# A change to a kernel

A Trainium2 kernel in raw Bass. Each change is traced through the code before it is run; then its result is given, and at the end why.

## The inputs

From the reference program:

~~~python
kernel_name = 'mk_adaln_d1_jaxref_r4_392f64'
~~~

The reference program's inputs, by name, type and shape:

~~~text
L0_attn_x: float32 [8, 512, 256]
L0_attn_gamma_h: float32 [256]
L0_attn_wq_h: float32 [256, 512]
L0_attn_wkv_h: float32 [256, 1024]
L0_attn_wo_h: float32 [512, 256]
L0_attn_ln_g: float32 [256]
L0_attn_ln_b: float32 [256]
L0_attn_wqkv_l: float32 [256, 1536]
L0_attn_wo_l: float32 [512, 256]
L0_attn_rt_q: float32 [256]
L0_attn_rt_kv: float32 [256]
L0_ffn_W_fc: float32 [1024, 256]
L0_ffn_W_proj: float32 [256, 1024]
L0_c: float32 [8, 256]
L0_wmod: float32 [256, 1536]
~~~

## The kernel

This version passes the check below. Parts that the changes do not touch are left out, as marked.

~~~python
from contextlib import ExitStack
import numpy as np
import concourse.bass as bass
from concourse import mybir
F32 = mybir.dt.float32
F32R = mybir.dt.float32r
BF16 = mybir.dt.bfloat16
I32 = mybir.dt.int32
ALU = mybir.AluOpType
ACT = mybir.ActivationFunctionType
AX = mybir.AxisListType
P = 128
B, N, D = 8, 512, 256
H, DH = 8, 64
INNER = H * DH
W = 64
SEL = 256
F = 4 * D
STEPS = 5
T = N // P
KD = D // P
PAIRS = H // 2
NW = N // W
FT = F // P
WF_HIGH = 3 * KD
LOW_PARTS = 3 * KD + 1
LIGHT = PAIRS * T
HEAVY = PAIRS * (SEL // P)
# ... lines 29 to 35 stand in the diff
    2: [("HT", 1), ("Q", 2)],
    3: [("HV", 1)],
    4: [("K", 2)],
    5: [("Q", 3)],
    6: [("K", 3)],
    7: [("HV", 0), ("Z3", 0), ("Z3", 1)],
    8: [("FC", 0), ("FC", 1)],
    9: [("HQ", 0), ("FC", 2), ("YA", 0)],
    10: [("FC", 3), ("YA", 1), ("SR", 0)],
    11: [("FC", 4), ("YA", 2)],
    12: [("FC", 5), ("YA", 3), ("HK", 0)],
    13: [("RK", 0), ("FC", 6), ("YA", 4), ("SR", 1)],
    14: [("FC", 7), ("YA", 5)],
    15: [("YA", 6), ("ZT", 0)],
    16: [("YA", 7), ("ZT", 1), ("RK", 1)],
# ... lines 51 to 60 left out
FIRST_WEIGHTS = [u for units in FIRST_UNITS.values() for u in units]
MLP_UNITS = ("HO", "Z3", "FC", "YA")
NEXT_UNITS = ("ZT", "SR", "RK", "NQ", "NK", "NV")
PROJECTED_AHEAD = [("NQ", 1), ("NK", 1), ("NV", 0), ("NV", 1), ("NV", 2)]
def slot_units(slot, first, last):
    units = [u for u in SLOT_UNITS[slot]
             if not (first and u[0] in MLP_UNITS) and not (last and u[0] in NEXT_UNITS)]
    return units + FIRST_UNITS.get(slot, []) if first else units
def iteration_units(first, last):
    return [u for s in range(SLOTS) for u in slot_units(s, first, last)]
SEGMENTS = {
    "setup": [("SC", 0), ("MB", 0), ("MC", 0)] + [("MR", i) for i in range(3)],
    "start": [("ZT", 0), ("ZT", 1), ("SR", 0), ("NQ", 0), ("NK", 0), ("RK", 0), ("NV", 0), ("SR", 1), ("NV", 1),
              ("NQ", 1), ("NV", 2), ("RK", 1), ("NK", 1)],
    "first": iteration_units(True, False),
# ... lines 76 to 104 left out
    bank, before = i % BANKS, i // BANKS
# ... lines 106 to 109 left out
    if segment == "loop":
        return bank, b * USES["loop"][bank] + (before - USES["loop"][bank])
    return bank, before
def chunk_tokens(segment, i):
    if segment == "tail":
        half, f = divmod(i, FT)
        return f, slice(half * N // 2, (half + 1) * N // 2)
    return i, slice(0, N)
def norm_tokens(segment, i):
    half, k = divmod(i, KD)
    tiles = half_tiles(half if segment == "tail" else None)
# ... lines 121 to 131 stand in the diff
                       w_fc, w_proj, c, wmod, out):
    with ExitStack() as ctx:
        def sb(name, shape, dt=F32):
            return ctx.enter_context(nc.sbuf_tensor(name, shape, dt))
        def sem(name):
            return ctx.enter_context(nc.semaphore(name))
        mod_rows = nc.dram_tensor("mod_rows", [B, 4 * D], F32, kind="Internal").ap()
        sorted_rows = [nc.dram_tensor(f"sorted_rows{r}", [N, D], F32, kind="Internal").ap() for r in range(2)]
        routed_out = nc.dram_tensor("routed_out", [N, D], F32, kind="Internal").ap()
        ident = sb("ident", [P, P])
        ones_bf = sb("ones_bf", [P, 2], BF16)
# ... lines 143 to 153 left out
        wprojT = [sb(f"wprojT{i}", [P, FT, D], F32R) for i in range(2)]
        wo_light = sb("wo_light", [P, PAIRS, D])
        wo_heavy = sb("wo_heavy", [P, PAIRS, D])
        xa = sb("xa", [P, T, D])
        h1 = sb("h1", [P, T, D])
        hn = sb("hn", [P, T, D])
        bn6 = sb("bn6", [P, 3, T, 6])
        mv = sb("mv", [P, 3, T, 2])
        veps = sb("veps", [P, 4, T])
        rstd = sb("rstd", [P, 4, T])
        musq = sb("musq", [P, T])
# ... lines 165 to 172 stand in the diff
        late = sb("late", [P, 1792])
        score_row = late[:, 0:512]
        greater = late[:, 512:1536].bitcast(BF16).rearrange("p (t n) -> p t n", t=T)
        tie = late[:, 1536:1792].bitcast(BF16).rearrange("p (t n) -> p t n", t=T)
        qT = sb("qT", [P, 2, N])
        kT = sb("kT", [P, 2, N])
        v = sb("v", [P, T, INNER])
        v_r = sb("v_r", [P, SEL // P, INNER])
        probs = sb("probs", [P, T + 1, 2 * SEL])
        probsT = sb("probsT", [P, 512])
        row_min = sb("row_min", [P, 3, 2])
        row_sum = sb("row_sum", [P, 3, 2])
        row_inv = sb("row_inv", [P, 3, 2])
        loT = sb("loT", [P, PAIRS, N])
# ... lines 187 to 189 left out
        qT_r = qT[:, :, :].rearrange("p a (c n) -> p (a c) n", c=2)
        kT_r = kT[:, :, :].rearrange("p a (c n) -> p (a c) n", c=2)
# ... lines 192 to 198 left out
        h2T = xT
        hT = [sb(f"hT{i}", [P, 2, KD, SEL], F32R) for i in range(2)]
        hid = sb("hid", [P, 3, N])
        hid_parts = [sb(f"hid_parts{i}", [P, 2, N], F32R) for i in range(2)]
# ... lines 203 to 206 left out
        membrane = sb("membrane", [P, 2, 2 * D])
        raw_wmod = [loT[:, 0:3, :].rearrange("p t n -> p (t n)"), late[:, 0:1536]]
        raw_wqkv = [hid[:, :, :].rearrange("p t n -> p (t n)"),
                    probs[:, 0:3, :].rearrange("p a n -> p (a n)")]
        raw_wq = loT[:, 2:4, :]
        raw_wkv = [hid[:, 0:2, :].rearrange("p t n -> p (t n)"), v_r[:, :, :].rearrange("p t n -> p (t n)")]
        raw_wfc = [x2[:, :, :], spikes[:, :, :].rearrange("p a n -> p (a n)").rearrange("p (t d) -> p t d", t=T)]
        raw_wproj = [membrane[:, :, :].rearrange("p a n -> p (a n)"), lx[:, :, :].rearrange("p a n -> p (a n)")]
        silu = hn[0:B, 0:3, :]
        siluT = sb("siluT", [P, KD, B])
        silu_first = h1[:, 0, :].rearrange("p (k n) -> p k n", k=KD)
# ... lines 218 to 232 stand in the diff
        small_loaded = sem("small_loaded")
        c_loaded = sem("c_loaded")
        wmod_norm_loaded = sem("wmod_norm_loaded")
        wmod_rest_loaded = sem("wmod_rest_loaded")
        wqkv_loaded = sem("wqkv_loaded")
        wr_loaded = sem("wr_loaded")
        wmlp_loaded = sem("wmlp_loaded")
        wo_loaded = sem("wo_loaded")
        exp_c = sem("exp_c")
        setup_chain = sem("setup_chain")
        silu_ready = sem("silu_ready")
# ... lines 244 to 247 left out
        scores_ready = sem("scores_ready")
        min_ready = sem("min_ready")
        exp_ready = sem("exp_ready")
# ... lines 251 to 253 left out
        pT_copied = sem("pT_copied")
        oT_ready = sem("oT_ready")
        oT_copied = sem("oT_copied")
# ... lines 257 to 309 left out
        def mlp_weight(part, unit):
            kind, i = unit
            if kind == "WF":
                return wfcT[part][:, i // 2, (i % 2) * 512:(i % 2 + 1) * 512]
            return wprojT[part][:, 2 * i:2 * i + 2, :].rearrange("p a n -> p (a n)")
# ... lines 315 to 318 left out
        def square_low(eng, segment, b, i):
            _, cols = chunk_tokens(segment, i)
            low, count = low_made_of(segment, b, i)
            squared, square = (hid_squared, hid_square[:, cols]) if low is hid_low else \
                (tail_squared, hid_square[:, N // 2:N])
            if segment == "tail" and i % 2 == 0:
                square = hid_square[:, 0:N // 2]
# ... lines 326 to 330 left out
            eng.tensor_tensor(square, hid_relu[:, i % 2, cols], hid_relu[:, i % 2, cols],
# ... lines 332 to 334 left out
            eng.tensor_tensor(hid_parts[1][:, i % 2, cols], square, hid_parts[0][:, i % 2, cols].bitcast(F32),
                              ALU.subtract).then_inc(low, 1)
        def final(eng, n, half):
# ... lines 338 to 343 left out
            eng.tensor_tensor(sp2, sp2, x2[:, 2 * half:2 * half + 2, :], ALU.add).then_inc(final_ready, 1)
        def seal_waits(eng):
            eng.sem_inc(waits_passed, 1)
        block = ctx.enter_context(nc.Block())
        @block.sync
        def _(sp):
# ... lines 350 to 353 left out
            load_wmod(slice(0, 2 * D), wmod_norm_loaded)
# ... lines 355 to 357 left out
            for i, a in enumerate((rt_q, rt_kv)):
                sp.dma_start(router[:, i, :], a.partition_broadcast(P)).then_inc(small_loaded, 16)
            load_wmod(slice(2 * D, 6 * D), wmod_rest_loaded)
            sp.dma_start(raw_wkv[1], wkv_h[P:2 * P, :]).then_inc(wr_loaded, 16)
            sp.wait_ge(zeros_made, 1)
            sp.dma_start(routed_out[0:SEL, :].rearrange("(p r) d -> p (r d)", p=P),
                         probs[:, T, :]).then_inc(zero_rows_stored, 16)
# ... lines 365 to 379 left out
            def mod_row(n, first, last):
                row = mod_rows[n:n + 1, first * D:last * D] if isinstance(n, int) else \
                    mod_rows[bass.ds(n, 1), first * D:last * D]
                return row.rearrange("a n -> (a n)").partition_broadcast(P)
            def batch(t, n):
                a = t[n:n + 1] if isinstance(n, int) else t[bass.ds(n, 1)]
                return a.rearrange("a (t p) d -> p (a t) d", p=P)
            def load_sorted(segment, n):
# ... lines 388 to 391 left out
                for r in range(2):
                    sp.dma_start(routed[:, r, :, :], sorted_rows[r][N - SEL:N, :].rearrange(
# ... lines 394 to 398 left out
            def store_ho(segment, b):
# ... lines 400 to 402 left out
                sp.dma_start(routed_out[N - SEL:N, :].rearrange("(t p) d -> p t d", p=P),
                             ho).then_inc(ho_stored, 16)
            def iteration(segment, b, first=False, last=False):
# ... lines 406 to 411 left out
                if not first:
# ... lines 413 to 416 left out
                if not first:
# ... lines 418 to 423 left out
                if not first:
# ... lines 425 to 427 left out
            iteration("first", 0, first=True)
# ... lines 429 to 438 left out
        def _(pool):
            pool.memset(ident[:, :], 0.0).then_inc(consts_made, 1)
# ... lines 441 to 444 left out
            pool.affine_select(out=ident[:, :], in_=ident[:, :], compare_op=ALU.not_equal, fill=1.0, base=0,
                               pattern=[[-1, P]], channel_multiplier=1).then_inc(consts_made, 1)
            pool.affine_select(out=later[:, :], in_=later[:, :], compare_op=ALU.is_gt, fill=0.0, base=0,
                               pattern=[[1, P]], channel_multiplier=-1).then_inc(consts_made, 1)
            pool.memset(veps[:, :, :], 1.0).then_inc(final_ready, 1)
            pool.memset(probs[:, T - 1:T + 1, :], 0.0).then_inc(zeros_made, 1)
            pool.wait_ge(consts_made, 6)
            pool.wait_ge(final_ready, 1)
            def rstd_of(i, chain, count, tiles=range(T)):
                ts = slice(tiles.start, tiles.stop)
                pool.tensor_scalar(veps[:, i, ts], mv[:, i, ts, 1], 1e-5, 1.0, ALU.add, ALU.mult).then_inc(chain, 1)
# ... lines 456 to 461 left out
            def rstd2(n):
# ... lines 463 to 467 left out
                pool.tensor_tensor(musq[:, :], musq[:, :], mv[:, 1, :, 1], ALU.add).then_inc(pool_chain, 1)
# ... lines 469 to 482 left out
            def scatter(segment, n, r, t):
                if t == 0:
                    wait_drained(pool, segment, n - 1, ("RK", r))
                    pool.wait_ge(hn_ready, n + 1)
                    if not (isinstance(n, int) and n == 0):
# ... lines 488 to 491 left out
            def save_rank(n):
                if not (isinstance(n, int) and n == 0):
# ... lines 494 to 502 left out
                seal_waits(pool)
                for t in range(T):
                    there = tail_gathered if in_tail and t >= T // 2 else rows_gathered
                    pool.indirect_dma_start(out=gathered[:, t, :], out_offset=None, in_=routed_out,
                                            in_offset=bass.IndirectOffsetOnAxis(ap=rank_kept[:, t:t + 1], axis=0)
                                            ).then_inc(there, 16)
            def rstd3(n, half=None):
                count = n + 1 + (half or 0)
                pool.wait_ge(mv3_ready, count)
                seal_waits(pool)
                rstd_of(2, pool_chain3, count, half_tiles(half)).then_inc(rstd3_ready, 1)
# ... lines 514 to 521 stand in the diff
                pool.wait_ge(lx_loaded, 16 * b + 16)
                wait_drained(pool, segment, b, ("LO", t))
                pool.tensor_tensor(lx[:, t, :], lx[:, t, :], lg[:, t % 2, :], ALU.add).then_inc(lx_ready, 1)
            def unit(segment, b, u):
                kind, i = u
                if kind == "FC":
                    if segment != "tail" or i % 2 == 0:
                        square_low(pool, segment, b, i)
                elif kind == "ZT":
                    low_part(segment, b, i)
                elif kind == "LO":
                    add_x(segment, b, i)
            def iteration(segment, b, first=False, last=False):
                for s in range(SLOTS):
                    for u in slot_units(s, first, last):
                        unit(segment, b, u)
                    if not first:
# ... lines 539 to 557 left out
                if not first:
# ... lines 559 to 563 left out
            pool.memset(probs[:, 0, :], 0.0).then_inc(zeros_made, 1)
# ... lines 565 to 569 left out
            iteration("first", 0, first=True)
# ... lines 571 to 580 left out
        def _(act):
# ... lines 582 to 585 left out
            act.activation(silu[:, 1, :], silu[:, 0, :], ACT.Exp, scale=-1.0).then_inc(exp_c, 1)
            act.wait_ge(wqkv_loaded, 32)
            for k in range(KD):
                act.activation(wqkv[0][:, k, :], raw_wqkv[k], ACT.Copy).then_inc(high_made, 1)
# ... lines 590 to 593 left out
            def query(segment, b, unit):
                kind, i = unit
                ps, free = drain(segment, b, unit)
                dst = qT_r[:, 2 * i:2 * i + 2, :] if kind == "HQ" else qT[:, i % 2, :]
                src = ps[:, :].rearrange("p (a n) -> p a n", a=2) if kind == "HQ" else ps[:, :]
                act.activation(dst, src, ACT.Copy, scale=-SCALE).then_inc(free, 1)
            def unit(segment, b, u):
                kind, i = u
                if kind in ("Q", "NQ", "HQ"):
                    query(segment, b, u)
                elif kind in ("K", "NK"):
                    ps, free = drain(segment, b, u)
                    act.activation(kT[:, i % 2, :], ps[:, :], ACT.Copy).then_inc(free, 1)
                elif kind == "HK":
                    ps, free = drain(segment, b, u)
                    act.activation(kT_r[:, 2 * i:2 * i + 2, :], ps[:, :].rearrange("p (a n) -> p a n", a=2),
                                   ACT.Copy).then_inc(free, 1)
                elif kind == "ZT":
# ... lines 612 to 617 left out
                    act.activation(full[:, i, :], ps[:, :], ACT.Identity, bias=ln_cols[:, 1, i:i + 1],
                                   scale=ln_cols[:, 0, i:i + 1]).then_inc(free, 1)
                elif kind == "Z3":
# ... lines 621 to 627 left out
                    col = slice(n, n + 1) if isinstance(n, int) else bass.ds(n, 1)
                    k, _, cols = norm_tokens(segment, i)
                    act.activation(full[:, k, cols], ps[:, cols], ACT.Identity, bias=shift_b[:, k, col],
                                   scale=scale_b[:, k, col]).then_inc(free, 1)
                elif kind in ("WF", "WP"):
                    ps, _ = drain(segment, b, u)
                    act.activation(mlp_weight(0, u), ps[:, :], ACT.Copy).then_inc(high_made, 1)
                elif kind == "SR":
# ... lines 636 to 638 left out
                    act.activation(score_row, ps[:, :], ACT.Copy).then_inc(free, 1)
                elif kind == "HT":
                    ps, _ = drain(segment, b, u)
                    for k in range(KD):
                        ins = act.activation(hT[0][:, i, k, :], ps[:, k * SEL:(k + 1) * SEL], ACT.Identity,
                                             scale=gamma_cols[:, 1, k:k + 1])
                    ins.then_inc(hT_high, 1)
                elif kind == "FC":
# ... lines 647 to 652 left out
                    _, cols = chunk_tokens(segment, i)
                    act.activation(hid_relu[:, i % 2, cols], ps[:, cols], ACT.Relu).then_inc(free, 1)
                    wait_drained(act, segment, b, u)
                    if i >= 2 or segment == "tail" or segment == "last":
                        act.wait_ge(hid_used, n - 1)
                    act.activation(hid_parts[0][:, i % 2, cols], hid_relu[:, i % 2, cols],
                                   ACT.Square).then_inc(hid_high, 1)
            def routed_weights(k):
                act.wait_ge(wr_loaded, 48)
                act.activation(wq_r[0][:, k, :], raw_wq[:, k, :], ACT.Copy).then_inc(high_made, 1)
                act.activation(wkv_r[0][:, k, :], raw_wkv[k], ACT.Copy).then_inc(high_made, 1)
            def exp_step(n, s):
                act.wait_ge(min_ready, n + 1)
# ... lines 666 to 691 stand in the diff
                    if first and s in (1, 2):
                        routed_weights(s - 1)
                    if not (first and s == 0):
                        copy_pT(n - 1, (s - 1) % SLOTS)
                    if not (last and s + 2 >= SLOTS):
                        exp_step(n + 2, (s + 2) % SLOTS)
                    for u in slot_units(s, first, last):
                        unit(segment, b, u)
                    if not (last and s + 1 >= SLOTS):
                        normalize(n + 1, (s + 1) % SLOTS)
            for u in SEGMENTS["start"]:
# ... lines 703 to 706 left out
            iteration("first", 0, first=True)
# ... lines 708 to 710 left out
            copy_pT(SLOTS * B - 1, SLOTS - 1)
# ... lines 712 to 714 left out
        def _(pe):
            def fill(segment, b, unit):
                bank, before = bank_use(segment, b, unit)
                if not (isinstance(before, int) and before == 0):
                    pe.wait_ge(drained[bank], before)
                return ps_unit[bank], filled[bank]
            def split_product(ps, w, w_cols, a, a_cols):
                n = 0
                for k in range(KD):
                    for wi, ai in ((0, 0), (0, 1), (1, 0)):
                        ins = pe.matmul(ps, w(wi, k, w_cols), a(ai, k, a_cols), start=(n == 0), stop=(n == 3 * KD - 1))
                        n += 1
                return ins
            def unit(segment, b, u):
# ... lines 729 to 731 left out
                    return
                if segment == "first" and u in (("HV", 0), ("HV", 1)):
                    pe.wait_ge(low_made, LOW_PARTS)
                if segment == "first" and u == ("WF", 0):
                    pe.wait_ge(wmlp_loaded, 64)
                ps, full_bank = fill(segment, b, u)
                if kind in ("Q", "K", "NQ", "NK"):
                    if u == ("NQ", 0):
                        pe.wait_ge(xT_high, 2 * b + 4)
                        pe.wait_ge(xT_low, 2 * b + 4)
                    c0 = (0 if kind in ("Q", "NQ") else INNER) + i * P
# ... lines 743 to 749 stand in the diff
                        pe.wait_ge(sorted_loaded, 32 * b + 32)
                    for k in range(KD):
                        for t in range(2):
                            ins = pe.transpose(ps[:, k * SEL + t * P:k * SEL + t * P + P],
                                               routed[:, i, t, k * P:k * P + P], ident[:, :])
                elif kind in ("HQ", "HK"):
                    r = 0 if kind == "HQ" else 1
                    if i == 0:
                        pe.wait_ge(hT_high, 2 * b + 1 + r)
                        if bank_use(segment, b, u)[0] != bank_use(segment, b, ("HT", r))[0]:
                            wait_drained(pe, segment, b, ("HT", r))
                    w = wq_r if kind == "HQ" else wkv_r
                    for j in range(2):
                        c0 = (2 * i + j) * P
                        ins = split_product(ps[:, j * SEL:(j + 1) * SEL], lambda p, k, cc: w[p][:, k, cc],
                                            slice(c0, c0 + P), lambda p, k, cc: hT[p][:, r, k, cc], slice(0, SEL))
                elif kind == "HV":
                    ins = split_product(ps[:, :], lambda p, k, cc: hT[p][:, 1, k, cc], slice(i * P, i * P + P),
                                        lambda p, k, cc: wkv_r[p][:, k, cc], slice(INNER, 2 * INNER))
                elif kind == "LO":
                    pe.wait_ge(oT_copied, SLOTS * b + LIGHT)
# ... lines 771 to 773 left out
                elif kind == "HO":
                    pe.wait_ge(oT_copied, SLOTS * b)
# ... lines 776 to 778 left out
                elif kind == "ZT":
                    pe.wait_ge(z_ready, b + 2)
                    for t in range(T):
                        ins = pe.transpose(ps[:, t * P:(t + 1) * P], xa[:, t, i * P:(i + 1) * P], ident[:, :])
                elif kind == "Z3":
                    k, tiles, _ = norm_tokens(segment, i)
                    pe.wait_ge(z3_ready, b + (i // KD if segment == "tail" else 0))
                    for t in tiles:
                        ins = pe.transpose(ps[:, t * P:(t + 1) * P], gathered[:, t, k * P:(k + 1) * P], ident[:, :])
                elif kind == "WF":
                    k, g = divmod(i, 2)
                    for t in range(4):
                        ins = pe.transpose(ps[:, t * P:(t + 1) * P], raw_wfc[g][:, t, k * P:(k + 1) * P], ident[:, :])
                elif kind == "WP":
                    for a in range(2):
                        for dt in range(KD):
                            f = 2 * i + a
                            ins = pe.transpose(ps[:, a * D + dt * P:a * D + (dt + 1) * P],
                                               raw_wproj[dt][:, f * P:(f + 1) * P], ident[:, :])
                elif kind == "SR":
                    pe.wait_ge(score_ready, 2 * b + 3 + i)
                    for t in range(T):
                        ins = pe.transpose(ps[:, t * P:(t + 1) * P], score[:, i, t:t + 1].to_broadcast([P, P]),
                                           ident[:, :])
# ... lines 803 to 809 left out
                elif kind == "FC":
# ... lines 811 to 816 left out
                    f, cols = chunk_tokens(segment, i)
                    ins = split_product(ps[:, cols], lambda p, k, cc: wfcT[p][:, k, cc], slice(f * P, f * P + P),
                                        lambda p, k, cc: h2T[p][:, k, cc], cols)
                ins.then_inc(full_bank, 1)
            def project(segment, b, i):
                n = FT * (b - 1) + i
                f, tokens = chunk_tokens(segment, i)
                if i == 0:
                    pe.wait_ge(y_free, 2 * b)
                pe.wait_ge(hid_high, n + 1)
                pe.wait_ge(*low_made_of(segment, b, i))
                for t in range(tokens.start // P, tokens.stop // P):
                    for j, (hi, wi) in enumerate(((0, 0), (0, 1), (1, 0))):
                        ins = pe.matmul(ps_y[t // 2][:, (t % 2) * D:(t % 2 + 1) * D],
                                        hid_parts[hi][:, i % 2, t * P:(t + 1) * P], wprojT[wi][:, f, :],
                                        start=(f == 0 and t % 2 == 0 and j == 0),
# ... lines 833 to 841 stand in the diff
                    p, m = divmod(s, T)
                    if s == 0:
# ... lines 844 to 894 stand in the diff
                    n = SLOTS * b + s
                    if not (last and s + 2 >= SLOTS):
                        scores(segment, b, n + 2, (s + 2) % SLOTS)
                    for u in slot_units(s, first, last):
                        unit(segment, b, u)
                    turn(n, s)
                    if not (first and s == 0):
                        attend(segment, b, n - 1, (s - 1) % SLOTS)
                if not last:
                    wait_drained(pe, segment, b, *PROJECTED_AHEAD)
            pe.wait_ge(consts_made, 6)
            pe.wait_ge(silu_ready, 1)
            ps, full_bank = fill("setup", 0, ("SC", 0))
            for k in range(KD):
                ins = pe.transpose(ps[:, k * B:(k + 1) * B], silu[:, 2, k * P:(k + 1) * P], ident[0:B, 0:B])
# ... lines 910 to 937 left out
            iteration("first", 0, first=True)
# ... lines 939 to 941 left out
            attend("tail", B, SLOTS * B - 1, SLOTS - 1)
# ... lines 943 to 945 left out
        def _(dve):
# ... lines 947 to 960 left out
            def center(n):
                if isinstance(n, int) and n == 0:
# ... lines 963 to 966 left out
                for t in range(T):
                    ins = dve.scalar_tensor_tensor(out=xa[:, t, :], in0=xa[:, t, :], scalar=mv[:, 0, t, 0:1],
                                                   in1=mod_a[:, 0, :], op0=ALU.subtract, op1=ALU.mult)
                ins.then_inc(ln_chain, 1)
            def modulate(n):
                dve.wait_ge(ln_chain, 3 * n + 2)
                dve.wait_ge(rstd1_ready, n + 1)
                for t in range(T):
                    ins = dve.scalar_tensor_tensor(out=h1[:, t, :], in0=xa[:, t, :], scalar=rstd[:, 0, t:t + 1],
                                                   in1=mod_a[:, 1, :], op0=ALU.mult, op1=ALU.add)
# ... lines 977 to 987 left out
            def router_scores(n, r):
                if isinstance(n, int) and n == 0 and r == 0:
# ... lines 990 to 992 left out
                for t in range(T):
                    ins = dve.tensor_tensor_reduce(products[:, t, :], h1[:, t, :], router[:, r, :], 1.0, 0.0,
                                                   ALU.mult, ALU.add, score[:, r, t:t + 1])
                ins.then_inc(score_ready, 1)
            def second_norm(n):
                dve.wait_ge(mv2_ready, n + 1)
                dve.wait_ge(rstd2_ready, n + 1)
                for t in range(T):
                    ins = dve.tensor_scalar(xa[:, t, :], h1[:, t, :], mv[:, 1, t, 0:1], rstd[:, 1, t:t + 1],
                                            ALU.subtract, ALU.mult)
                ins.then_inc(z_ready, 1)
            def compare(segment, n, r, tiles=range(T)):
# ... lines 1005 to 1009 left out
                for j in tiles:
                    s = score[:, r, j:j + 1]
                    e = (j + 1) * P
                    dve.tensor_scalar(greater[:, j, 0:e], score_row[:, 0:e], s, None, ALU.is_gt)
                    if j < T - 1:
                        dve.tensor_scalar(greater[:, j, e:N], score_row[:, e:N], s, None, ALU.is_ge)
                    ins = dve.scalar_tensor_tensor(out=tie[:, j, :], in0=score_row[:, j * P:e], scalar=s,
                                                   in1=later[:, :], op0=ALU.is_equal, op1=ALU.mult)
                if tiles.stop == T:
                    ins.then_inc(compared, 1)
            def high_part(segment, b, unit):
                kind, i = unit
# ... lines 1022 to 1029 stand in the diff
                    dve.tensor_tensor(parts[1][:, k, cols], full[:, k, cols], parts[0][:, k, cols].bitcast(F32),
                                      ALU.subtract).then_inc(h2_low, 1)
            def add_rows(n, half=None):
                dve.wait_ge(lx_ready, T * n + T)
                if half is None:
                    dve.wait_ge(rows_gathered, 64 * n + 64)
                elif half == 0:
                    dve.wait_ge(rows_gathered, 64 * n + 32)
                else:
                    dve.wait_ge(tail_gathered, 32)
                dve.wait_ge(final_ready, 2 * n + 1)
                ts = slice(half_tiles(half).start, half_tiles(half).stop)
                dve.tensor_tensor(x2[:, ts, :], lx[:, ts, :], gathered[:, ts, :], ALU.add).then_inc(x2_ready, 1)
# ... lines 1043 to 1053 left out
            def third_norm(n, half=None):
# ... lines 1055 to 1057 left out
                for t in half_tiles(half):
                    ins = dve.tensor_scalar(gathered[:, t, :], x2[:, t, :], mv[:, 2, t, 0:1], rstd[:, 2, t:t + 1],
                                            ALU.subtract, ALU.mult)
                ins.then_inc(z3_ready, 1)
            def neuron(b, half, step, chunks=FT):
                n = b - 1
                done = 2 * (STEPS - 1) * n + (STEPS - 1) * half
                yh = ps_y[half][:, :]
                spk = spikes[:, half, :]
                if step == 1:
                    dve.wait_ge(hid_used, FT * n + chunks)
                    dve.wait_ge(out_stored, 32 * n + 16)
                    dve.tensor_scalar(spk, yh, THRESHOLDS[0], None, ALU.is_gt).then_inc(lif_chain, 1)
                    return
                dve.wait_ge(lif_chain, done + step - 1)
                dve.scalar_tensor_tensor(out=spk, in0=yh, scalar=THRESHOLDS[step - 1], in1=spk, op0=ALU.is_gt,
# ... lines 1074 to 1090 stand in the diff
                    ps, free = drain(segment, b, u)
                    dve.wait_ge(high_made, WF_HIGH + FIRST_WEIGHTS.index(u) + 1)
                    dve.tensor_tensor(mlp_weight(1, u), ps[:, :], mlp_weight(0, u).bitcast(F32),
                                      ALU.subtract).then_inc(free, 1)
                elif kind in ("V", "NV", "HV"):
                    if segment == "start":
                        dve.wait_ge(mod_stored, 32)
                    ps, free = drain(segment, b, u)
                    dve.tensor_copy(v_r[:, i, :] if kind == "HV" else v[:, i, :], ps[:, :]).then_inc(free, 1)
                elif kind == "HT":
                    ps, free = drain(segment, b, u)
                    dve.wait_ge(hT_high, 2 * b + i + 1)
                    for k in range(KD):
                        ins = dve.scalar_tensor_tensor(
                            out=hT[1][:, i, k, :], in0=ps[:, k * SEL:(k + 1) * SEL], scalar=gamma_cols[:, 1, k:k + 1],
                            in1=hT[0][:, i, k, :].bitcast(F32), op0=ALU.mult, op1=ALU.subtract)
# ... lines 1107 to 1121 left out
                elif kind in ("ZT", "Z3"):
                    high_part(segment, b, u)
            def routed_weights(k):
                dve.wait_ge(high_made, KD + 1 + 2 * k)
                dve.tensor_tensor(wq_r[1][:, k, :], raw_wq[:, k, :], wq_r[0][:, k, :].bitcast(F32),
                                  ALU.subtract).then_inc(low_made, 1)
                dve.wait_ge(high_made, KD + 2 + 2 * k)
                dve.tensor_tensor(wkv_r[1][:, k, :], raw_wkv[k], wkv_r[0][:, k, :].bitcast(F32),
                                  ALU.subtract).then_inc(low_made, 1)
            NEURON = {17: [(0, 1), (0, 2)], 18: [(0, 3), (0, 4), (0, 5)], 19: [(1, 1), (1, 2)],
                      20: [(1, 3), (1, 4), (1, 5)]}
            def stages(segment, b, s, first, last):
                if not first:
# ... lines 1135 to 1158 left out
            def iteration(segment, b, first=False, last=False):
                for s in range(SLOTS):
                    n = SLOTS * b + s
                    if first and s in (2, 3):
                        routed_weights(s - 2)
                    if not (first and s < 2):
                        copy_out(n - 2, (s - 2) % SLOTS)
                    if not (last and s + 1 >= SLOTS):
                        invert(n + 1, (s + 1) % SLOTS)
                    if not (last and s + 2 >= SLOTS):
                        minimum(n + 2, (s + 2) % SLOTS)
                    if not last and s == 7:
                        stats2(b + 1)
                    for u in slot_units(s, first, last):
                        unit(segment, b, u)
                    stages(segment, b, s, first, last)
            step = [0]
            def link(ins):
# ... lines 1177 to 1184 stand in the diff
            dve.tensor_tensor(silu[:, 2, :], silu[:, 0, :], silu[:, 1, :], ALU.mult).then_inc(silu_ready, 1)
            dve.memset(marks[:, 1:2], 0.0).then_inc(y_free, 2)
            dve.memset(marks[:, 2:3], 0.0).then_inc(out_stored, 16)
            ps, free = drain("setup", 0, ("SC", 0))
            columns = ps[:, 0:KD * B].rearrange("p (k b) -> p k b", k=KD)
            dve.tensor_copy(silu_first, columns[:, :, 0:1].to_broadcast([P, KD, P]))
            dve.tensor_copy(siluT[:, :, :], columns).then_inc(free, 1)
            stats1(0)
            ps, free = drain("setup", 0, ("MB", 0))
            dve.tensor_copy(mod_a[:, 1, :], ps[:, 0:D])
            dve.tensor_scalar(mod_a[:, 0, :], ps[:, D:2 * D], 1.0, None, ALU.add).then_inc(free, 1)
# ... lines 1196 to 1200 left out
            cols = ps[:, 0:4 * B].rearrange("p (q b) -> p q b", q=4)
            dve.tensor_copy(shift_b[:, :, :], cols[:, 0:KD, :])
            dve.tensor_scalar(scale_b[:, :, :], cols[:, KD:2 * KD, :], 1.0, None, ALU.add).then_inc(free, 1)
            second_norm(0)
            for k in range(KD):
                dve.wait_ge(high_made, k + 1)
                dve.tensor_tensor(wqkv[1][:, k, :], raw_wqkv[k], wqkv[0][:, k, :].bitcast(F32),
                                  ALU.subtract).then_inc(low_made, 1)
# ... lines 1209 to 1211 left out
            dve.tensor_scalar(mod_norm[:, 0:D], ps[0:B, D:2 * D], 1.0, None, ALU.add).then_inc(free, 1)
# ... lines 1213 to 1216 left out
            high_part("start", -1, ("ZT", 0))
            high_part("start", -1, ("ZT", 1))
# ... lines 1219 to 1222 left out
            link(dve.scalar_tensor_tensor(out=mod_gate, in0=gates_sign, scalar=-1.0, in1=gates_abs,
                                          op0=ALU.add, op1=ALU.mult))
# ... lines 1225 to 1238 left out
            iteration("first", 0, first=True)
# ... lines 1240 to 1242 left out
            copy_out(SLOTS * B - 2, SLOTS - 2)
            copy_out(SLOTS * B - 1, SLOTS - 1)
# ... lines 1245 to 1269 left out
def kernel(**inputs):
# ... lines 1271 to 1280 left out
    args.append(nc.dram_tensor("out_x", (B, N, D), F32, kind="ExternalOutput").ap())
    adaln_block_kernel(nc, *args)
    return _run(nc, [arrays], core_ids=[0]).results[0]["out_x"]
~~~

## The check

Each version is built for the chip and then run in the instruction-level simulator with its race detector on. The run must end, and the outputs must be finite and agree with the reference within bounds. A version can fail by a data race, a semaphore race, a deadlock, NaN or inf, wrong values, a read of memory that it has not written, or a refusal by the build. The simulator fills memory that was never written with NaN and refuses most reads of bytes that still belong to an earlier tile.

## Change 1, to the kernel above

~~~diff
--- before.py
+++ after.py
@@ -29,7 +29,6 @@
 SLOTS = LIGHT + HEAVY
 SCALE = DH ** -0.5
 BANKS = 2
-MASKED = 3.0e38
 SLOT_UNITS = {
     0: [("HT", 0), ("V", 3)],
     1: [("HO", 0), ("HO", 1)],
@@ -121,11 +120,15 @@
     return k, tiles, slice(tiles.start * P, tiles.stop * P)
 def half_tiles(half):
     return range(T) if half is None else range(half * T // 2, (half + 1) * T // 2)
-def score_columns(s):
+def score_columns(s, part):
     if s >= LIGHT:
         return 0, SEL
     m = s % T
-    return (W if m == 0 else 0), (SEL - W if m == T - 1 else SEL)
+    return (W if m == 0 and part == 0 else 0), (2 * W if m == T - 1 and part == 1 else 3 * W)
+def probs_columns(s, part):
+    lo, hi = score_columns(s, part)
+    first = part * SEL if s >= LIGHT else (1 - part) * 3 * W
+    return slice(first + lo, first + hi)
 def probs_buffer(s):
     return s % T if s < LIGHT else (1, 2, T)[(s - LIGHT) % 3]
 def adaln_block_kernel(nc, x, gamma_h, wq_h, wkv_h, wo_h, ln_g, ln_b, wqkv_l, wo_l, rt_q, rt_kv,
@@ -165,8 +168,7 @@
         score = sb("score", [P, 2, T])
         marks = sb("marks", [P, 4])
         full = sb("full", [P, 2, N])
-        xT_ring = [sb(f"xT{i}", [P, KD, W + N], F32R) for i in range(2)]
-        xT = [t[:, :, W:W + N] for t in xT_ring]
+        xT = [sb(f"xT{i}", [P, KD, N], F32R) for i in range(2)]
         rank = sb("rank", [P, 2, T], I32)
         rank_kept = sb("rank_kept", [P, T], I32)
         mod_a = full[:, 0, :].rearrange("p (a d) -> p a d", a=2)
@@ -218,15 +220,15 @@
         mod_norm, mod_gate, gates, gates_abs = (v[0:B, i, :] for i in range(4))
         gates_sign = probsT[0:B, :]
         ps_scores = ctx.enter_context(nc.psum_tensor("ps_scores", [P, 2, 512], F32))
-        ps_pT = ctx.enter_context(nc.psum_tensor("ps_pT", [P, 512], F32))
-        ps_oT = ctx.enter_context(nc.psum_tensor("ps_oT", [P, 512], F32))
+        ps_oT = ps_scores[:, :, SEL:SEL + P]
+        ps_turned = ctx.enter_context(nc.psum_tensor("ps_turned", [P, 2, 512], F32))
+        ps_pT = ps_turned[:, :, 0:SEL]
         ps_y = [ctx.enter_context(nc.psum_tensor(f"ps_y{i}", [P, 512], F32)) for i in range(2)]
         ps_unit = [ctx.enter_context(nc.psum_tensor(f"ps_unit{i}", [P, 512], F32)) for i in range(BANKS)]
         filled = [sem(f"filled{i}") for i in range(BANKS)]
         drained = [sem(f"drained{i}") for i in range(BANKS)]
         consts_made = sem("consts_made")
         zeros_made = sem("zeros_made")
-        masks_made = sem("masks_made")
         zero_rows_stored = sem("zero_rows_stored")
         x_loaded = sem("x_loaded")
         mod_a_loaded = sem("mod_a_loaded")
@@ -514,8 +516,6 @@
             def low_part(segment, b, k):
                 wait_drained(pool, segment, b, ("ZT", k))
                 pool.wait_ge(xT_high, 2 * b + k + 3)
-                pool.tensor_tensor(xT_ring[1][:, k, 0:W], full[:, k, N - W:N], xT_ring[0][:, k, 0:W].bitcast(F32),
-                                   ALU.subtract)
                 pool.tensor_tensor(xT[1][:, k, :], full[:, k, :], xT[0][:, k, :].bitcast(F32),
                                    ALU.subtract).then_inc(xT_low, 1)
             def add_x(segment, b, t):
@@ -666,26 +666,30 @@
                 if isinstance(n, int) and n == 0:
                     act.wait_ge(zero_rows_stored, 16)
                     act.wait_ge(zeros_made, 2)
-                lo, hi = score_columns(s)
-                base = 0 if s < LIGHT else SEL
-                for h in range(2):
-                    ins = act.activation(probs[:, probs_buffer(s), h * SEL + lo:h * SEL + hi],
-                                         ps_scores[:, h, base + lo:base + hi], ACT.Exp,
-                                         bias=row_min[:, s % 3, h:h + 1], scale=-1.0,
-                                         accum_out=row_sum[:, s % 3, h:h + 1])
+                for part in range(2):
+                    lo, hi = score_columns(s, part)
+                    ins = act.activation(probs[:, probs_buffer(s), probs_columns(s, part)],
+                                         ps_scores[:, part, lo:hi], ACT.Exp,
+                                         bias=row_min[:, s % 3, part:part + 1], scale=-1.0,
+                                         accum_out=row_sum[:, s % 3, part:part + 1])
                 ins.then_inc(exp_ready, 1)
             def normalize(n, s):
                 act.wait_ge(inv_ready, n + 1)
-                lo, hi = score_columns(s)
-                for h in range(2):
-                    part = probs[:, probs_buffer(s), h * SEL + lo:h * SEL + hi]
-                    ins = act.activation(part, part, ACT.Identity, scale=row_inv[:, s % 3, h:h + 1])
+                for part in range(2):
+                    rows = probs[:, probs_buffer(s), probs_columns(s, part)]
+                    ins = act.activation(rows, rows, ACT.Identity, scale=row_inv[:, s % 3, part:part + 1])
                 ins.then_inc(probs_ready, 1)
             def copy_pT(n, s):
                 act.wait_ge(pT_ready, n + 1)
                 if not (isinstance(n, int) and n == 0):
                     act.wait_ge(oT_ready, n)
-                act.activation(probsT[:, :], ps_pT[:, :], ACT.Copy).then_inc(pT_copied, 1)
+                if s < LIGHT:
+                    act.activation(probsT[:, 0:6 * W].rearrange("p (i c n) -> p c i n", i=3, c=2),
+                                   ps_pT[:, :, 0:3 * W].rearrange("p c (i n) -> p c i n", i=3),
+                                   ACT.Copy).then_inc(pT_copied, 1)
+                else:
+                    act.activation(probsT[:, :].rearrange("p (c n) -> p c n", c=2), ps_pT,
+                                   ACT.Copy).then_inc(pT_copied, 1)
             def iteration(segment, b, first=False, last=False):
                 for s in range(SLOTS):
                     n = SLOTS * b + s
@@ -743,7 +747,7 @@
                     ins = split_product(ps[:, :], lambda p, k, cc: wqkv[p][:, k, cc], slice(c0, c0 + P),
                                         lambda p, k, cc: xT[p][:, k, cc], slice(0, N))
                 elif kind in ("V", "NV"):
-                    ins = split_product(ps[:, :], lambda p, k, cc: xT_ring[p][:, k, cc], slice(i * P, i * P + P),
+                    ins = split_product(ps[:, :], lambda p, k, cc: xT[p][:, k, cc], slice(i * P, i * P + P),
                                         lambda p, k, cc: wqkv[p][:, k, cc], slice(2 * INNER, 3 * INNER))
                 elif kind == "HT":
                     if i == 0:
@@ -833,9 +837,7 @@
                                         stop=(f == FT - 1 and t % 2 == 1 and j == 2))
                 ins.then_inc(hid_used, 1)
             def scores(segment, b, n, s):
-                if isinstance(n, int) and n == 0:
-                    pe.wait_ge(masks_made, 2)
-                else:
+                if n > 0:
                     pe.wait_ge(exp_ready, n)
                 heads = [slice(h * DH, (h + 1) * DH) for h in range(2)]
                 if s < LIGHT:
@@ -844,51 +846,66 @@
                         wait_drained(pe, segment, b, ("NQ", 0), ("NK", 0))
                     if m == 0 and p > 1:
                         wait_drained(pe, segment, b, ("Q", p), ("K", p))
-                    for w, h in ((0, 0), (1, 1), (1, 0), (0, 1)):
-                        lo = W if m == 0 or w == 1 else 0
-                        hi = SEL - W if m == T - 1 or w == 0 else SEL
-                        first_key, query = m * P - W + lo, m * P + w * W
-                        ins = pe.matmul(ps_scores[w * W:(w + 1) * W, h, lo:hi],
+                    for h, c in ((0, 0), (1, 1), (1, 0), (0, 1)):
+                        w = h ^ c
+                        lo, hi = score_columns(s, w)
+                        first_key, query = m * P + (w - 1) * W, m * P + w * W
+                        ins = pe.matmul(ps_scores[c * W:(c + 1) * W, w, lo:hi],
                                         qT[heads[h], p % 2, query:query + W],
-                                        kT[heads[h], p % 2, first_key:first_key + hi - lo], start=True, stop=True)
+                                        kT[heads[h], p % 2, first_key + lo:first_key + hi], start=True, stop=True)
                 else:
                     p, j = divmod(s - LIGHT, SEL // P)
                     if j == 0 and p % 2 == 0:
                         wait_drained(pe, segment, b, ("HQ", p // 2), ("HK", p // 2))
-                    for h in range(2):
-                        ins = pe.matmul(ps_scores[:, h, SEL:2 * SEL], qT_r[heads[h], p, j * P:(j + 1) * P],
-                                        kT_r[heads[h], p, :], start=True, stop=True)
+                    for h, c in ((0, 0), (1, 1), (1, 0), (0, 1)):
+                        query = j * P + c * W
+                        ins = pe.matmul(ps_scores[c * W:(c + 1) * W, h, 0:SEL],
+                                        qT_r[heads[h], p, query:query + W], kT_r[heads[h], p, :],
+                                        start=True, stop=True)
                 ins.then_inc(scores_ready, 1)
             def turn(n, s):
                 pe.wait_ge(probs_ready, n + 1)
                 if not (isinstance(n, int) and n == 0):
                     pe.wait_ge(pT_copied, n)
-                for t in range(2):
-                    for h in range(2):
-                        ins = pe.transpose(ps_pT[:, (2 * t + h) * P:(2 * t + h + 1) * P],
-                                           probs[:, probs_buffer(s), h * SEL + t * P:h * SEL + (t + 1) * P],
-                                           ident[:, :])
+                runs = (2, 0, 1) if s < LIGHT else range(4)
+                for i, run in enumerate(runs):
+                    for c in range(2):
+                        rows = slice(c * W, (c + 1) * W)
+                        ins = pe.transpose(ps_pT[:, c, i * W:(i + 1) * W],
+                                           probs[rows, probs_buffer(s), run * P:(run + 1) * P], ident[rows, rows])
                 ins.then_inc(pT_ready, 1)
             def attend(segment, b, n, s):
                 pe.wait_ge(pT_copied, n + 1)
-                if not (isinstance(n, int) and n == 0):
+                if n > 0:
                     pe.wait_ge(oT_copied, n)
+                pe.wait_ge(exp_ready, min(n + 4, SLOTS * B))
+                halves = [slice(i * W, (i + 1) * W) for i in range(2)]
                 if s < LIGHT:
                     p, m = divmod(s, T)
-                    values = [v[:, (m + t) % T, :] for t in range(2)]
                     if p == 0 and m == 2:
                         wait_drained(pe, segment, b, ("V", 3))
+                    turned = probsT[:, 0:6 * W].rearrange("p (i c n) -> p i c n", i=3, c=2)
+                    cols = [slice(p * P + h * DH, p * P + (h + 1) * DH) for h in range(2)]
+                    for g, h in ((0, 0), (1, 1), (1, 0), (0, 1)):
+                        both = probsT[halves[g], h * W:h * W + 2 * (3 - 2 * h) * W].rearrange(
+                            "p (w n) -> p w n", w=2)[:, :, 0:W]
+                        ins = pe.matmul(ps_oT[halves[h], g, :], v[halves[g], m, cols[h]], both,
+                                        start=True, stop=m == (T - 1, 0)[g])
+                    for g, h in ((0, 0), (1, 1), (1, 0), (0, 1)):
+                        if m != (T - 1, 0)[g]:
+                            w = 1 - g
+                            ins = pe.matmul(ps_oT[halves[h], g, w * W:(w + 1) * W], v[halves[g], m + 1 - 2 * g, cols[h]],
+                                            turned[halves[g], 2, h ^ w, :], start=False, stop=True)
                 else:
                     p, _ = divmod(s - LIGHT, SEL // P)
-                    values = [v_r[:, t, :] for t in range(2)]
                     if s == LIGHT:
                         wait_drained(pe, segment, b, ("HV", 0), ("HV", 1))
-                for t in range(2):
-                    for h in range(2):
-                        c0 = p * P + h * DH
-                        ins = pe.matmul(ps_oT[h * DH:(h + 1) * DH, 0:P], values[t][:, c0:c0 + DH],
-                                        probsT[:, (2 * t + h) * P:(2 * t + h + 1) * P],
-                                        start=(t == 0), stop=(t == 1))
+                    turned = probsT[:, :].rearrange("p (c i n) -> p i c n", c=2, i=4)
+                    cols = [slice(p * P + h * DH, p * P + (h + 1) * DH) for h in range(2)]
+                    for t in range(2):
+                        for g, h in ((0, 0), (1, 1), (1, 0), (0, 1)):
+                            ins = pe.matmul(ps_oT[halves[h], g, :], v_r[halves[g], t, cols[h]],
+                                            turned[halves[g], 2 * h + t, :, :], start=(t == 0), stop=(t == 1))
                 ins.then_inc(oT_ready, 1)
             def iteration(segment, b, first=False, last=False):
                 for s in range(SLOTS):
@@ -1022,8 +1039,6 @@
                 n, highs, parts = (b + 1, xT_high, xT) if kind == "ZT" else (b - 1, h2_high, h2T)
                 k, _, cols = norm_tokens(segment, i)
                 wait_drained(dve, segment, b, unit)
-                if kind == "ZT":
-                    dve.tensor_copy(xT_ring[0][:, k, 0:W], full[:, k, N - W:N])
                 dve.tensor_copy(parts[0][:, k, cols], full[:, k, cols]).then_inc(highs, 1)
                 if kind == "Z3":
                     dve.wait_ge(highs, KD * n + i + 1)
@@ -1074,17 +1089,24 @@
                                          op1=ALU.add).then_inc(y_free if step == STEPS else lif_chain, 1)
             def minimum(n, s):
                 dve.wait_ge(scores_ready, n + 1)
-                lo, hi = score_columns(s)
-                base = 0 if s < LIGHT else SEL
-                dve.tensor_reduce(row_min[:, s % 3, :], ps_scores[:, :, base + lo:base + hi], AX.X,
-                                  ALU.min).then_inc(min_ready, 1)
+                (lo, hi), other = score_columns(s, 0), score_columns(s, 1)
+                if (lo, hi) == other:
+                    ins = dve.tensor_reduce(row_min[:, s % 3, :], ps_scores[:, :, lo:hi], AX.X, ALU.min)
+                else:
+                    dve.tensor_reduce(row_min[:, s % 3, 0:1], ps_scores[:, 0, lo:hi], AX.X, ALU.min)
+                    lo, hi = other
+                    ins = dve.tensor_reduce(row_min[:, s % 3, 1:2], ps_scores[:, 1, lo:hi], AX.X,
+                                            ALU.min)
+                ins.then_inc(min_ready, 1)
             def invert(n, s):
                 dve.wait_ge(exp_ready, n + 1)
                 dve.reciprocal(row_inv[:, s % 3, :], row_sum[:, s % 3, :]).then_inc(inv_ready, 1)
             def copy_out(n, s):
                 dve.wait_ge(oT_ready, n + 1)
+                dve.wait_ge(scores_ready, min(n + 5, SLOTS * B))
                 dst, (p, m) = (loT, divmod(s, T)) if s < LIGHT else (hoT, divmod(s - LIGHT, SEL // P))
-                dve.tensor_copy(dst[:, p, m * P:(m + 1) * P], ps_oT[:, 0:P]).then_inc(oT_copied, 1)
+                dve.tensor_reduce(dst[:, p, m * P:(m + 1) * P], ps_oT.rearrange("p g n -> p n g"), AX.X,
+                                  ALU.add).then_inc(oT_copied, 1)
             def unit(segment, b, u):
                 kind, i = u
                 if kind in ("WF", "WP"):
@@ -1177,8 +1199,6 @@
                 step[0] += 1
                 ins.then_inc(setup_chain, 1)
                 dve.wait_ge(setup_chain, step[0])
-            dve.memset(ps_scores[0:W, :, SEL - W:SEL], MASKED).then_inc(masks_made, 1)
-            dve.memset(ps_scores[W:P, :, 0:W], MASKED).then_inc(masks_made, 1)
             dve.wait_ge(exp_c, 1)
             link(dve.tensor_scalar(silu[:, 1, :], silu[:, 1, :], 1.0, None, ALU.add))
             link(dve.reciprocal(silu[:, 1, :], silu[:, 1, :]))
~~~

### Trace

1. Hunks in order.
- `MASKED` goes. `score_columns(s, part)` and `probs_columns` give each 64-query half its own 192-key band.
- `xT_ring` becomes plain `xT`.
- PSUM: `ps_oT` becomes columns 256:384 of both `ps_scores` banks. `ps_turned` takes two banks, and `ps_pT` is its first 256 columns.
- `masks_made` goes, with its memsets and wait.
- Pool `low_part` loses its ring copy.
- ACT: exp and normalize work by part, and `copy_pT` copies both banks at once.
- PE: V reads `xT`. Scores, turn and attend are now 64-row products, with a new `exp_ready` wait in attend.
- DVE: the ring copy goes. `minimum` may split, and `copy_out` becomes an add reduction with a new wait.

2. Constants: LIGHT = 4*4 = 16, HEAVY = 8, SLOTS = 24, SLOTS*B = 192. PSUM holds ps_scores 2, ps_turned 2, ps_y 2 and ps_unit 2, which is 8 banks. It fits.

3. Bands. `first_key = m*P + (w-1)*W`.
- m=0, w=0 starts at -64 with lo=64, so key 0.
- m=1, w=0 gives keys 64:256. m=1, w=1 gives 128:320.
- m=3, w=1 has hi=128, so keys 384:512.

All are in range. `minimum` and exp use the same lo:hi, so no unwritten score column is read. This closes the removed masks. The only printed `masks_made` wait goes with its increments.

4. Turn, light. Part 1 sits in probs 0:192 and part 0 in 192:384.
- Run 2 (256:384) is w=0, block m. Run 0 is w=1, block m.
- Run 1 has w=1's first half of block m+1 on partitions 0:64, and w=0's second half of block m-1 on 64:128.

Are edge columns unwritten? At m=0 probs 192:256 of buffer 0 is skipped, and at m=3 probs 128:192 of buffer 3. `pool.memset(probs[:, 0, :], 0.0)` and `probs[:, T - 1:T + 1, :]` fill them, and exp waits `zeros_made, 2`. Heavy slots use buffers 1, 2 and 4 only. No NaN there.

5. Attend, light. probsT block 2i+c holds head w^c, so head 0 has blocks 0 and 3, head 1 has 1 and 2.
- `h*W : h*W + 2*(3-2h)*W`, cut in two with the first W taken, gives 0 and 3 for h=0, and 1 and 2 for h=1. Right.
- The third piece: g=0 has w=1 and block m+1, skipped at m=3. g=1 has w=0 and block m-1, skipped at m=0. `turned[..., 2, h ^ w, :]` picks the right c.
- V blocks are now unshifted, which matches `xT`. Block 3 is first needed at m=2, where `wait_drained(pe, segment, b, ("V", 3))` stands.

6. Heavy. Runs 2h+t come from probs h*256+t*128. `turned[halves[g], 2*h + t]` yields (c, n), 128 queries. The two g partials lie in two banks and are added by `copy_out`, a VectorE reduction with one PSUM input and fp32 SBUF output. Legal.

7. Accumulation bits. For each (bank g, partition half h), the first matmul with `start=True` covers all 128 columns, then `start=False` adds. Groups of h=0 and h=1 lie in different quadrants, which the Trainium skill's PSUM page calls independent. Later scores clear bits in these banks, but only after attend's accumulation in program order. Sums hold.

8. Cross-engine use of the shared banks, n=5.
- attend(5) waits `exp_ready` 9, so exp(8) and minimum(8) are done.
- copy_out(5) waits oT_ready 6 and `scores_ready` 10, so scores(9) has finished. exp(9) waits min_ready 10, and minimum(9) follows copy_out(5) on DVE in slot 7.
- attend(6) waits oT_copied 6.

No engine pair meets. At the end `min(195, 192)` is met by the last exp.

9. Cycle? copy_out(5) in DVE slot 7 needs scores(9) at the head of PE slot 7, which needs exp(8) from ACT slot 6, fed by minimum(8) in DVE slot 6. No backward edge appears among printed lines.

10. `if n > 0` replaces `isinstance` guards and `min(n + 4, SLOTS * B)` is new, while other lines allow for n being a register expression. How such an expression compares is not printed, and the loop lines are left out. This stays open and is not decided here; a comparison taken as true would make `min` return 192 in the loop.

11. PE against PE, row tiles. Row tile and bank:
- turn: rows c, bank c.
- attend: rows g, bank g.
- heavy scores: rows h, bank h.
- light scores: rows `heads[h]`, bank `w = h ^ c`. Here (1,1) is row tile 64 into bank 0, and (0,1) is row tile 0 into bank 1.

Before the change, light scores wrote bank h from rows h, and attend used all 128 rows in its own bank. So the row-to-bank pairing is newly broken.

12. Inside light scores: (0,0) writes bank 0, partitions 0:64; (1,1) writes bank 0, partitions 64:128. These are different row tiles, one bank, different quadrants. The Trainium skill's PSUM page quotes a rule forbidding different row tiles in one bank at once, yet its measured collision is per bank and quadrant. Alone this is doubtful.

13. Is there a pair in one quadrant too? Slot n+1 ends with attend(n), and slot n+2 begins with scores(n+4). For n=1 (m=1), attend's last matmul is (g,h) = (0,1): row tile 0, `ps_oT[64:128, 0, 64:128]`, bank 0. Then scores(5), p=1, m=1: (0,0), then (h,c) = (1,1): row tile 64, `ps_scores[64:128, 0, 0:192]`, bank 0. Same bank, same quadrants 2 and 3, different row tiles.

14. What orders them? scores(5) waits `exp_ready` 5. attend(1) already waited `exp_ready`, min(1+4, 192) = 5, so the wait passes at once. No wait on `oT_ready` stands on PE. At m=1 no `wait_drained` applies. Only queue order remains, and the Trainium skill's TensorE page has matmuls in distinct tiles starting about 4 ns apart and running together. The columns differ, but the collision is by bank and quadrant. This occurs in the first iteration with plain integers, so step 10 is not needed for it.

15. Can (0,0) between them separate the two? It uses row tile 0 and column tile 0, while attend's last uses column tile 64; those are disjoint array tiles. So nothing printed closes it.

16. Remaining: `copy_pT` waits pT_ready and the earlier oT_ready, covering probsT reuse. `turn` waits pT_copied n. Pool and DVE ring copies leave with their only printed reader, the V unit.

17. Weighing. Arithmetic, bands, layout and cross-engine waits hold. The fault met first in the printed lines is the unordered PE write pair in bank 0, partitions 64:128, from attend(1) to scores(5). The register comparison is second and unresolved. The forecast is a PSUM conflict, with real doubt over whether the checker separates row tiles on one queue.

Verdict before the run: it fails with a data race (chance of passing: 45 in 100).

### Result

The version failed with a data race.

~~~text
PsumBankConflict: PSUM bank conflict (core 0): PE WRITE(ps_scores) and the earlier PE WRITE(ps_scores) both use PSUM bank 0, partitions 64-95, and nothing orders them: the earlier instruction is PE instruction #160 and engine PE is only synchronized with PE instructions through #148. PSUM collision: two Tensor Engine matmuls from different row tiles (stationary operands at SBUF partitions 0 and 64, tiling mode 64x64) write the same PSUM bank quadrant (partitions 64-127 and 64-127) without ordering. The PE array runs different row tiles of one tiling mode concurrently; on trn2 this is NRT error 1004 (PSUM_COLLISION) at 4 or more fp32 columns per matmul and silently wrong sums at 1-2 columns.
Prior Instruction I-4330 :  PE Matmult out=[dt.float32@ps_scores_set+65856:[[1024, 64], [1, 64]]] in=[dt.float32@probsT_set+256:[[512, 64], [1, 64]], dt.float32@v_set+576:[[2048, 64], [1, 64]]] start_tensor_calc=False stop_tensor_calc=True tile_size=(64, 64) tile_position=(0, 64)  update:S[oT_ready]++1
Current Instruction I-4333 :  PE Matmult out=[dt.float32@ps_scores_set+65600:[[1024, 64], [1, 128]]] in=[dt.float32@kT_set+66048:[[1024, 64], [1, 128]], dt.float32@qT_set+66048:[[1024, 64], [1, 64]]] start_tensor_calc=True stop_tensor_calc=True tile_size=(64, 64) tile_position=(64, 64) 
~~~

## Trying a fix

Steps 11 to 15 found this fault. Step 13's pair appears one slot earlier: v_set+576 marks `attend(0)`'s last matmul and ps_scores_set+65600 `scores(4)`'s (1,1), rows 0 and 64 into bank 0, partitions 64-127. `scores(n)` needs `oT_ready` n-3.

~~~diff
--- before.py
+++ after.py
@@ -840,4 +840,6 @@
                 if n > 0:
                     pe.wait_ge(exp_ready, n)
+                if not (isinstance(n, int) and n < 4):
+                    pe.wait_ge(oT_ready, n - 3)
                 heads = [slice(h * DH, (h + 1) * DH) for h in range(2)]
                 if s < LIGHT:
~~~

Slot k issues scores(k+2) after attend(k-2), so `scores(n)` waits for count n-3, already owed by earlier PE work; n-2 would deadlock. Completion of that last matmul separates the row tiles. Attend after scores is ordered through `exp_ready`, and turn and heavy scores keep one row tile per bank. The main risk is step 10: `min(n + 4, SLOTS * B)` may choose 192 on a loop register and deadlock. Chance of passing: 72 in 100.

The patched version passed the check.

The pass confirms that waiting for `oT_ready` n-3 cures the pair: attend(n-4) completes before scores(n) writes; the patched version was not run on a chip. It gives up overlap of those products. Heavy scores already match attend's row tile in each bank, so there the wait is not needed for this fault. The deadlock feared over `min(n + 4, SLOTS * B)` did not appear. The same wait also orders a second pair, in bank 1, partitions 64-127: attend's (g,h) = (1,1) writes there from row tile 64, and the light scores' (0,1) from row tile 0.

## Why change 1 failed

The rule comes from the Trainium skill's PSUM page: two TensorE writes from different row tiles of one tiling mode into one bank and quadrant collide unless something orders them.

Before change 1, attend wrote its own bank, `ps_oT`, with a 128-row contraction, and light scores wrote bank h from the rows of head h.

A chip would be harmed: that page measured error 1004 at 4 or more columns, and these products write 64 and 128.

The trace in hindsight. The forecast was right. Steps 11 to 14 decided it: the row-to-bank pairing, then attend followed by scores with an `exp_ready` wait already met. Their mechanism holds, and step 13's pair is a real one, but step 17 places the first meeting one slot late. At p=1, m=0, `if m == 0 and p > 1` adds no drain either. The result settles step 17's doubt: the checker does separate row tiles on one queue. The patched version still writes one bank's two halves from different row tiles, so step 12's pair passes the check; the page's quoted bank-wide rule keeps the chip question open. Step 10 rested on left-out lines; the patched version keeps `if n > 0` and `min(n + 4, SLOTS * B)` and passes.

To carry over. When TensorE products from different row tiles share PSUM banks, tabulate the row tile for each bank and quadrant across all product kinds. Where two of one tiling mode differ, look for a wait or an explicit drain that actually orders the pair, since queue order does not.
